# A change to a kernel

A Trainium2 kernel in Tile. Each change is traced through the code before it is run; then its result is given, and at the end why.

## The inputs

From the reference program:

~~~python
kernel_name = 'mk_macaron_d1_jaxref_r8_122c66'
~~~

The reference program's inputs, by name, type and shape:

~~~text
L0_attn_x: float32 [4, 512, 512]
L0_attn_Wq: float32 [512, 4096]
L0_attn_Wk: float32 [512, 1024]
L0_attn_Wv: float32 [512, 1024]
L0_attn_Wo: float32 [4096, 512]
L0_attn_bo: float32 [512]
L0_ffn_Wq: float32 [64, 512]
L0_ffn_Wr: float32 [48, 64]
L0_ffn_aux_keys: float32 [128, 64]
L0_ffn_aux_values: float32 [128, 512]
L0_ffn_Wvd: float32 [32, 512]
L0_ffn_Wvu: float32 [512, 32]
L0_ffn_Wu1: float32 [128, 512]
L0_ffn_bu1: float32 [128]
L0_ffn_Wu2: float32 [1, 128]
L0_ffn_bu2: float32 [1]
L0_ffn_gate_w1: float32 []
L0_ffn_gate_bias: float32 []
L0_ffn_log_rel: float32 [128]
~~~

## The kernel

This version passes the check below.

~~~python
import math
from contextlib import ExitStack
import numpy as np
import concourse.bass as bass
import concourse.tile as tile
from concourse import mybir
from concourse.masks import make_identity
from concourse._compat import with_exitstack
F32 = mybir.dt.float32
F32R = mybir.dt.float32r
AF = mybir.ActivationFunctionType
ALU = mybir.AluOpType
AX = mybir.AxisListType
P = 128
B, T, C = 4, 512, 512
H, G, D = 32, 8, 128
REP = H // G
NT = B * T // P
TPB = T // P
NCH = C // P
BOT, RDIM, NSLOT, VB = 64, 48, 128, 32
EPS = 1e-5
NEG = -3.0e38
BIG = 3.0e38
GELU_C = 2.0 * math.sqrt(2.0 / math.pi)
QK = D ** -0.5
@with_exitstack
def block_kernel(ctx: ExitStack, tc: tile.TileContext, a: dict, out: bass.AP):
    nc = tc.nc
    V, S, PL, PE, SY = nc.vector, nc.scalar, nc.gpsimd, nc.tensor, nc.sync
    cp = ctx.enter_context(tc.tile_pool(name="cp", bufs=1))
    sp = ctx.enter_context(tc.tile_pool(name="sp", bufs=2))
    pp = ctx.enter_context(tc.tile_pool(name="pp", bufs=2, space=bass.MemoryType.PSUM))
    dp = ctx.enter_context(tc.tile_pool(name="dp", bufs=1, space=bass.MemoryType.DRAM))
    S.preload_act_table_set("natural_log_exp_and_others")
    def ps(tag, bufs, name):
        return pp.tile([P, 512], F32, tag=tag, bufs=bufs, name=name)
    def ps_proj(name):
        return ps("pj", 2, name)
    def ps_t(name):
        return ps("pt", 2, name)
    def const(name, shape, src=None, dt=F32):
        t = cp.tile(shape, dt, tag=name, name=name)
        if src is not None:
            SY.dma_start(t, src)
        return t
    acc = {}
    def acc_tile(t):
        acc[t] = sp.tile([P, C], F32, tag="acc", bufs=10, name=f"acc{t}")
        return acc[t]
    x_ap = a["x"]
    def xrow(ap, t):
        return ap[t * P : (t + 1) * P, :]
    ident = const("ident", [P, P])
    make_identity(nc, ident)
    mv1 = const("mv1", [P, NT, 2])
    negm1 = const("negm1", [P, NT])
    r1 = const("r1", [P, NT])
    nv1 = const("nv1", [P, NT])
    ln1 = const("ln1", [P, NT])
    gt1 = const("gt1", [P, NT])
    mv3 = const("mv3", [P, NT, 2])
    r3 = const("r3", [P, NT])
    nv3 = const("nv3", [P, NT])
    ln3 = const("ln3", [P, NT])
    gt3 = const("gt3", [P, NT])
    def bn(x_tile, mv):
        st = sp.tile([P, 6], F32, tag="st6", bufs=3, name="st6")
        V.bn_stats(st, x_tile)
        V.bn_aggr(mv, st)
    def rstd(var, mean, r, negm, k):
        ve = sp.tile([P, k], F32, tag="ve", bufs=2, name="ve")
        y = sp.tile([P, k], F32, tag="yy", bufs=2, name="yy")
        w = sp.tile([P, k], F32, tag="yw", bufs=2, name="yw")
        V.tensor_scalar_add(ve, var, EPS)
        S.activation(y, ve, AF.Ln)
        S.activation(y, y, AF.Exp, scale=-0.5)
        V.tensor_mul(w, y, y)
        V.tensor_mul(w, w, ve)
        V.tensor_scalar(w, w, -0.5, 1.5, ALU.mult, ALU.add)
        V.tensor_mul(r, y, w)
        V.tensor_scalar_mul(negm, mean, -1.0)
    for t in range(NT):
        xt = acc_tile(t) if t < 2 * TPB else sp.tile([P, C], F32, tag="xl", bufs=2, name=f"xs{t}")
        SY.dma_start(xt, xrow(x_ap, t))
        bn(xt, mv1[:, t, :])
        if t % 4 == 3:
            s = slice(t - 3, t + 1)
            rstd(mv1[:, s, 1], mv1[:, s, 0], r1[:, s], negm1[:, s], 4)
    fw = const("fw", [P, NCH, 192], a["fw"])
    wr = const("wr", [RDIM, BOT], a["wr"])
    wrt = const("wrt", [BOT, RDIM], a["wrt"])
    kt = const("kt", [BOT, NSLOT], a["kt"])
    lr = const("lr", [P, NSLOT], a["lr"].partition_broadcast(P))
    bu1 = const("bu1", [P, P], a["bu1"].partition_broadcast(P))
    wu2 = const("wu2", [P, P], a["wu2"].partition_broadcast(P))
    nbu2 = const("nbu2", [P, 1], a["bu2"].partition_broadcast(P))
    ngw1 = const("ngw1", [P, 1], a["gw1"].partition_broadcast(P))
    ngb = const("ngb", [P, 1], a["gb"].partition_broadcast(P))
    bo = const("bo", [P, C], a["bo"].partition_broadcast(P))
    cos = const("cos", [P, T], a["cos"])
    sin = const("sin", [P, T], a["sin"])
    mask = const("mask", [P, T], a["mask"])
    for c_ in (nbu2, ngw1, ngb):
        V.tensor_scalar_mul(c_, c_, -1.0)
    ones = const("ones", [P, P])
    V.memset(ones, 1.0 / (B * T))
    gm = const("gm", [BOT, 2 * NSLOT])
    p0 = ps_t("p_rk")
    PE.matmul(p0[:RDIM, :NSLOT], wrt, kt, start=True, stop=True)
    rkt = sp.tile([P, NSLOT], F32, tag="fs0", bufs=2, name="rkt")
    V.tensor_copy(rkt[:RDIM], p0[:RDIM, :NSLOT])
    p1 = ps_t("p_g")
    PE.matmul(p1[:BOT, :NSLOT], wr, rkt[:RDIM], start=True, stop=True)
    V.tensor_scalar_mul(gm[:, :NSLOT], p1[:BOT, :NSLOT], 1.0 / math.sqrt(RDIM))
    V.tensor_scalar_mul(gm[:, NSLOT:], kt, 1.0 / math.sqrt(BOT))
    avt = sp.tile([P, NCH, P], F32, tag="wraw", bufs=2, name="avt")
    wvd = sp.tile([P, NCH, P], F32, tag="wraw", bufs=2, name="wvd")
    SY.dma_start(avt, a["avt"])
    SY.dma_start(wvd, a["wvd"])
    v2 = const("v2", [P, P])
    p2 = ps_t("p_v2")
    for c in range(NCH):
        PE.matmul(p2[:, :P], avt[:, c, :], wvd[:, c, :], start=(c == 0), stop=(c == NCH - 1))
    V.tensor_copy(v2, p2[:, :P])
    wvu = sp.tile([P, C], F32, tag="wraw", bufs=2, name="wvu")
    SY.dma_start(wvu, a["wvu"])
    ws = const("ws", [P, C], None, F32R)
    V.tensor_scalar_mul(wvu, wvu, 0.5)
    V.tensor_copy(ws, wvu)
    for q in (32, 96):
        V.tensor_sub(ws[q : q + 32], wvu[q : q + 32], ws[q : q + 32].bitcast(F32))
    zst = {}
    def ffn_front(t, xt, negm, r, lcol, zpersist):
        h = sp.tile([P, C], F32, tag="h", bufs=2, name=f"h{t}")
        PL.tensor_scalar(h, xt, negm, r, ALU.add, ALU.mult)
        pt = ps_t(f"pht{t}")
        for c in range(NCH):
            PE.transpose(pt[:, c * P : (c + 1) * P], h[:, c * P : (c + 1) * P], ident)
        ht = sp.tile([P, NCH, P], F32, tag="ht", bufs=1, name=f"ht{t}")
        S.copy(ht.rearrange("p c t -> p (c t)"), pt)
        V.scalar_tensor_tensor(xt, h, 0.5, xt, ALU.mult, ALU.add)
        pj = ps_proj(f"pfp{t}")
        for c in range(NCH):
            PE.matmul(pj[:, :192], ht[:, c, :], fw[:, c, :], start=(c == 0), stop=(c == NCH - 1))
        q = sp.tile([P, BOT], F32, tag="fq", bufs=1, name=f"fq{t}")
        S.copy(q, pj[:, :BOT])
        xg = sp.tile([P, P], F32, tag="xg", bufs=2, name=f"xg{t}")
        V.tensor_add(xg, pj[:, BOT:192], bu1)
        pq = ps_t(f"pq{t}")
        PE.transpose(pq[:BOT, :P], q, ident)
        qt = sp.tile([BOT, P], F32, tag="fqt", bufs=1, name=f"fqt{t}")
        S.copy(qt, pq[:BOT, :P])
        pr = ps_t(f"pr{t}")
        PE.matmul(pr[:, : 2 * NSLOT], qt, gm, start=True, stop=True)
        ra = sp.tile([P, 2, NSLOT], F32, tag="ra", bufs=2, name=f"ra{t}")
        V.tensor_add(
            ra,
            pr[:, : 2 * NSLOT].rearrange("p (a n) -> p a n", a=2),
            lr.unsqueeze(1).broadcast_to([P, 2, NSLOT]),
        )
        m8 = sp.tile([P, 8], F32, tag="m8", bufs=2, name=f"m8{t}")
        rp = sp.tile([P, NSLOT], F32, tag="fs0", bufs=2, name=f"rp{t}")
        V.max(m8, ra[:, 0, :])
        V.match_replace(rp, m8, ra[:, 0, :], NEG)
        V.tensor_tensor(rp, rp, ra[:, 0, :], ALU.is_equal)
        V.scalar_tensor_tensor(rp, rp, NEG, ra[:, 1, :], ALU.mult, ALU.add)
        mx = sp.tile([P, 1], F32, tag="mx", bufs=3, name=f"mx{t}")
        V.tensor_reduce(mx, rp, AX.X, ALU.max, negate=True)
        l = sp.tile([P, 1], F32, tag="fl", bufs=3, name=f"fl{t}")
        S.activation(rp, rp, AF.Exp, bias=mx, accum_out=l)
        V.reciprocal(l, l)
        V.tensor_scalar_mul(rp, rp, l)
        pw = ps_t(f"pw{t}")
        PE.transpose(pw[:, :P], rp, ident)
        wt = sp.tile([P, P], F32, tag="wt", bufs=1, name=f"wt{t}")
        S.copy(wt, pw[:, :P])
        pz = ps_t(f"pz{t}")
        PE.matmul(pz[:, :P], v2, wt, start=True, stop=True)
        if zpersist and t >= 2 * TPB:
            z = cp.tile([P, P], F32R, tag=f"z{t}", name=f"z{t}")
        else:
            z = sp.tile([P, P], F32R, tag="zt", bufs=4, name=f"zt{t}")
        S.copy(z, pz[:, :P])
        V.tensor_sub(z[64:128], pz[64:128, :P], z[64:128].bitcast(F32))
        zst[t] = z
        if zpersist and t < 2 * TPB:
            SY.dma_start(xrow(z_d, t), z.bitcast(F32))
        g1 = sp.tile([P, P], F32, tag="g1", bufs=2, name=f"g1{t}")
        S.activation(g1, xg, AF.Square)
        PL.tensor_scalar(g1, g1, 0.044715, 1.0, ALU.mult, ALU.add)
        PL.tensor_mul(g1, g1, xg)
        PL.tensor_scalar(g1, g1, BIG, -54.0, ALU.min, ALU.max)
        S.activation(g1, g1, AF.Exp, scale=-GELU_C)
        PL.tensor_mul(xg, xg, wu2)
        V.tensor_scalar_add(g1, g1, 1.0)
        V.reciprocal(g1, g1)
        g2 = sp.tile([P, P], F32, tag="g2", bufs=1, name=f"g2{t}")
        V.tensor_tensor_reduce(
            out=g2, in0=g1, in1=xg, scale=1.0, scalar=0.0, op0=ALU.mult, op1=ALU.add, accum_out=lcol
        )
    def logvar(var, r, nv):
        vh = sp.tile([P, NT], F32, tag="lv0", bufs=1, name="vh")
        w = sp.tile([P, NT], F32, tag="lv1", bufs=1, name="lvw")
        d = sp.tile([P, NT], F32, tag="lv2", bufs=1, name="lvd")
        e = sp.tile([P, NT], F32, tag="lv3", bufs=1, name="lve")
        V.tensor_mul(vh, r, r)
        V.tensor_mul(vh, vh, var)
        V.tensor_scalar_add(w, vh, 1.0)
        V.tensor_scalar_add(d, w, -1.0)
        S.activation(w, w, AF.Ln)
        V.tensor_scalar(e, d, 0.0, None, ALU.is_equal)
        V.tensor_scalar_max(d, d, 1e-30)
        V.reciprocal(d, d)
        V.tensor_mul(d, d, w)
        V.tensor_add(d, d, e)
        V.tensor_mul(d, d, vh)
        s = sp.tile([P, 1], F32, tag="lvs", bufs=1, name="lvs")
        V.tensor_reduce(s, d, AX.X, ALU.add)
        pm = ps_t("pmean")
        PE.matmul(pm[:, :1], ones, s, start=True, stop=True)
        V.tensor_scalar_add(s, pm[:, :1], 1e-6)
        V.reciprocal(s, s)
        V.tensor_scalar(nv, d, s, 0.5, ALU.mult, ALU.mult)
    def gate(lcols, nv, g, k):
        e = sp.tile([P, k], F32, tag="ge", bufs=2, name="ge")
        V.tensor_scalar(e, lcols, nbu2, -80.0, ALU.subtract, ALU.max)
        S.activation(e, e, AF.Exp, scale=-1.0)
        V.tensor_scalar_add(e, e, 1.0)
        V.reciprocal(e, e)
        V.scalar_tensor_tensor(e, e, 2.5, nv, ALU.mult, ALU.add)
        V.tensor_scalar(e, e, 0.0, 5.0, ALU.max, ALU.min)
        V.tensor_scalar(e, e, -0.5, 1.0 / 1.5, ALU.add, ALU.mult)
        V.tensor_scalar(e, e, 0.0, 1.0, ALU.max, ALU.min)
        V.tensor_scalar(e, e, ngw1, ngb, ALU.mult, ALU.add)
        V.tensor_scalar_min(e, e, 80.0)
        S.activation(e, e, AF.Exp)
        V.tensor_scalar_add(e, e, 1.0)
        V.reciprocal(e, e)
        V.scalar_tensor_tensor(g, e, 0.05, e, ALU.is_ge, ALU.mult)
    def ffn_back(t, xt, gcol):
        po = ps_t(f"pfo{t}")
        PE.matmul(po, zst[t], ws, start=True, stop=True)
        V.scalar_tensor_tensor(xt, po, gcol, xt, ALU.mult, ALU.add)
    xh, xl = {}, {}
    def ln2(t):
        xt = acc[t]
        mv = sp.tile([P, 2], F32, tag="mv2", bufs=2, name=f"mv2{t}")
        bn(xt, mv)
        rr = sp.tile([P, 2], F32, tag="rr2", bufs=2, name=f"rr2{t}")
        rstd(mv[:, 1:2], mv[:, 0:1], rr[:, 0:1], rr[:, 1:2], 1)
        h = sp.tile([P, C], F32, tag="h", bufs=2, name=f"xn{t}")
        PL.tensor_scalar(h, xt, rr[:, 1:2], rr[:, 0:1], ALU.add, ALU.mult)
        PL.tensor_add(xt, xt, bo)
        k = t // 2
        if t % 2 == 0:
            xh[k] = sp.tile([P, NCH, 256], F32R, tag="xh", bufs=4, name=f"xh{k}")
            xl[k] = sp.tile([P, NCH, 256], F32R, tag="xl_", bufs=4, name=f"xl{k}")
        pt = ps_t(f"pxt{t}")
        for c in range(NCH):
            PE.transpose(pt[:, c * P : (c + 1) * P], h[:, c * P : (c + 1) * P], ident)
        pv = pt.rearrange("p (c t) -> p c t", c=NCH)
        o = (t % 2) * P
        S.copy(xh[k][:, :, o : o + P], pv)
        V.tensor_sub(xl[k][:, :, o : o + P], pv, xh[k][:, :, o : o + P].bitcast(F32))
    def split_w(src, tag, bufs, name):
        raw = sp.tile([P, 512], F32, tag="wraw", bufs=2, name=f"raw_{name}")
        SY.dma_start(raw, src)
        w = sp.tile([P, 2, 512], F32R, tag=tag, bufs=bufs, name=name)
        S.copy(w[:, 0, :], raw)
        PL.tensor_sub(w[:, 1, :], raw, w[:, 0, :].bitcast(F32))
        return w
    W = {}
    def load_w(key):
        hf, kind, g, r = key
        nm = f"w{kind}{hf}_{g}_{r}"
        if kind == "k":
            W[key] = split_w(a["wk"][g], "wkv", 2, nm)
        elif kind == "v":
            W[key] = split_w(a["wv"][g], "wkv", 2, nm)
        elif kind == "q":
            W[key] = split_w(a["wq"][g * REP + r], "wq", 4, nm)
        else:
            W[key] = split_w(a["wo"][g * REP + r], "wo", 5, nm)
    def proj(dst, w, k):
        for c in range(NCH):
            wh = w[:, 0, c * P : (c + 1) * P]
            wl = w[:, 1, c * P : (c + 1) * P]
            PE.matmul(dst, wh, xh[k][:, c, :], start=(c == 0), stop=False)
            PE.matmul(dst, wh, xl[k][:, c, :], start=False, stop=False)
            PE.matmul(dst, wl, xh[k][:, c, :], start=False, stop=(c == NCH - 1))
    def rope(pq, ct, st, shape, hi, lo, name):
        t1 = sp.tile([P, 512], F32, tag="rt1", bufs=1, name=f"t1{name}")
        rr = sp.tile([P, 512], F32, tag="rt2", bufs=3, name=f"rr{name}")
        def v(x, o=0, n=P):
            x = x[o : o + n]
            return x.rearrange("p (u t) -> p u t", u=shape) if shape > 1 else x
        def tb(x, o=0, n=P):
            x = x[o : o + n]
            return x.unsqueeze(1).broadcast_to([n, shape, 512 // shape]) if shape > 1 else x
        V.tensor_mul(v(t1), v(pq), tb(ct))
        V.tensor_mul(v(rr, 0, 64), v(pq, 64, 64), tb(st, 64, 64))
        V.tensor_mul(v(rr, 64, 64), v(pq, 0, 64), tb(st, 0, 64))
        PL.tensor_add(rr, rr, t1)
        S.copy(hi, rr)
        PL.tensor_sub(lo, rr, hi.bitcast(F32))
        return rr
    KV = {}
    QQ = {}
    def kv_proj(hf, g, b):
        nm = f"{hf}_{g}_{b}"
        pk = ps_proj(f"pk{nm}")
        for p in range(2):
            proj(pk[:, p * 256 : (p + 1) * 256], W[(hf, "k", g, 0)], b * 2 + p)
        kk = sp.tile([P, 2, 512], F32R, tag="kk", bufs=2, name=f"kk{nm}")
        kr = rope(pk, cos, sin, 1, kk[:, 0, :], kk[:, 1, :], f"k{nm}")
        pv = ps_proj(f"pv{nm}")
        for p in range(2):
            proj(pv[:, p * 256 : (p + 1) * 256], W[(hf, "v", g, 0)], b * 2 + p)
        vt = sp.tile([P, 512], F32, tag="vt", bufs=1, name=f"vt{nm}")
        S.copy(vt, pv)
        pt = ps_t(f"pvt{nm}")
        for j in range(TPB):
            PE.transpose(pt[:, j * P : (j + 1) * P], vt[:, j * P : (j + 1) * P], ident)
        vv = sp.tile([P, 2, 512], F32R, tag="vv", bufs=2, name=f"vv{nm}")
        S.copy(vv[:, 0, :], pt)
        V.tensor_sub(vv[:, 1, :], pt, vv[:, 0, :].bitcast(F32))
        KV[(g, b)] = (kk, vv, kr)
    def q_proj(hf, g, b, p):
        nm = f"{hf}_{g}_{b}_{p}"
        qs = []
        for u in range(2):
            pq = ps_proj(f"pq{nm}_{u}")
            for w in range(2):
                proj(pq[:, w * 256 : (w + 1) * 256], W[(hf, "q", g, 2 * u + w)], b * 2 + p)
            qq = sp.tile([P, 2, 512], F32R, tag="qq", bufs=3, name=f"qq{nm}_{u}")
            rr = rope(
                pq,
                cos[:, p * 256 : (p + 1) * 256],
                sin[:, p * 256 : (p + 1) * 256],
                2,
                qq[:, 0, :],
                qq[:, 1, :],
                f"q{nm}_{u}",
            )
            qs.append((qq, rr))
        QQ[(g, b, p)] = qs
    PP = {}
    def part_a(hf, g, b, i):
        kk, vv, kr = KV[(g, b)]
        n = (i + 1) * P
        pr = []
        for r in range(REP):
            qq, rr = QQ[(g, b, i // 2)][r // 2]
            o = (r % 2) * 256 + (i % 2) * P
            s = ps("psc", 2, f"s{hf}{g}{b}{i}{r}")
            if i == 0:
                PE.matmul(s[:, :n], rr[:, o : o + P], kr[:, :n], start=True, stop=True)
            else:
                PE.matmul(s[:, :n], qq[:, 0, o : o + P], kk[:, 0, :n], start=True, stop=False)
                PE.matmul(s[:, :n], qq[:, 0, o : o + P], kk[:, 1, :n], start=False, stop=False)
                PE.matmul(s[:, :n], qq[:, 1, o : o + P], kk[:, 0, :n], start=False, stop=True)
            pb = sp.tile([P, 512], F32, tag="pb", bufs=5, name=f"pb{hf}{g}{b}{i}{r}")
            mx = sp.tile([P, 2], F32, tag="amx", bufs=6, name=f"mx{hf}{g}{b}{i}{r}")
            V.tensor_tensor_reduce(
                out=pb[:, :n],
                in0=s[:, :n],
                in1=mask[:, T - n :],
                scale=-QK,
                scalar=BIG,
                op0=ALU.add,
                op1=ALU.min,
                accum_out=mx[:, 0:1],
            )
            S.activation(
                pb[:, :n], pb[:, :n], AF.Exp, scale=-1.0, bias=mx[:, 0:1], accum_out=mx[:, 1:2]
            )
            V.reciprocal(mx[:, 1:2], mx[:, 1:2])
            PL.tensor_scalar(pb[:, :n], pb[:, :n], mx[:, 1:2], 1.0, ALU.mult, ALU.mult)
            pr.append(pb)
        PP[(g, b, i)] = pr
    def part_b(hf, g, b, i):
        kk, vv, kr = KV[(g, b)]
        pr = PP.pop((g, b, i))
        nm = f"{hf}{g}{b}{i}"
        po = ps("po", 1, f"po{nm}")
        for j in range(i + 1):
            pt = ps_t(f"ppt{nm}{j}")
            for r in range(REP):
                PE.transpose(pt[:, r * P : (r + 1) * P], pr[r][:, j * P : (j + 1) * P], ident)
            tt = sp.tile([P, 2, 512], F32R, tag="tt", bufs=3, name=f"tt{nm}{j}")
            S.copy(tt[:, 0, :], pt)
            V.tensor_sub(tt[:, 1, :], pt, tt[:, 0, :].bitcast(F32))
            vh = vv[:, 0, j * P : (j + 1) * P]
            vl = vv[:, 1, j * P : (j + 1) * P]
            PE.matmul(po, vh, tt[:, 0, :], start=(j == 0), stop=False)
            PE.matmul(po, vl, tt[:, 0, :], start=False, stop=False)
            PE.matmul(po, vh, tt[:, 1, :], start=False, stop=(j == i))
        ot = sp.tile([P, 2, 512], F32R, tag="ot", bufs=1, name=f"ot{nm}")
        S.copy(ot[:, 0, :], po)
        V.tensor_sub(ot[:, 1, :], po, ot[:, 0, :].bitcast(F32))
        return ot
    def part_c(hf, g, b, i, ot):
        py = ps("py", 1, f"py{hf}{g}{b}{i}")
        for r in range(REP):
            w = W[(hf, "o", g, r)]
            oh = ot[:, 0, r * P : (r + 1) * P]
            ol = ot[:, 1, r * P : (r + 1) * P]
            PE.matmul(py, oh, w[:, 0, :], start=(r == 0), stop=False)
            PE.matmul(py, oh, w[:, 1, :], start=False, stop=False)
            PE.matmul(py, ol, w[:, 0, :], start=False, stop=(r == REP - 1))
        xt = acc[b * TPB + i]
        V.tensor_add(xt, py, xt)
    x1_d = dp.tile([B * T, C], F32, tag="x1d", name="x1d")
    z_d = dp.tile([2 * TPB * P, P], F32, tag="zd", name="z_d")
    base_d = dp.tile([B * T, C], F32, tag="based", name="based")
    logvar(mv1[:, :, 1], r1, nv1)
    def ffn1_acc(b):
        for t in range(b * TPB, (b + 1) * TPB):
            ffn_front(t, acc[t], negm1[:, t : t + 1], r1[:, t : t + 1], ln1[:, t : t + 1], False)
        s = slice(b * TPB, (b + 1) * TPB)
        gate(ln1[:, s], nv1[:, s], gt1[:, s], TPB)
        for t in range(b * TPB, (b + 1) * TPB):
            ffn_back(t, acc[t], gt1[:, t : t + 1])
    def ffn1_spill(k):
        ts_ = []
        for t in (2 * k, 2 * k + 1):
            xt = sp.tile([P, C], F32, tag="xl", bufs=2, name=f"xf{t}")
            SY.dma_start(xt, xrow(x_ap, t))
            ffn_front(t, xt, negm1[:, t : t + 1], r1[:, t : t + 1], ln1[:, t : t + 1], False)
            ts_.append((t, xt))
        s = slice(2 * k, 2 * k + 2)
        gate(ln1[:, s], nv1[:, s], gt1[:, s], 2)
        for t, xt in ts_:
            ffn_back(t, xt, gt1[:, t : t + 1])
            SY.dma_start(xrow(x1_d, t), xt)
    def load_x1(t):
        xt = acc_tile(t)
        SY.dma_start(xt, xrow(x1_d, t))
        ln2(t)
    def ffn3(t, spill):
        xt = acc[t]
        bn(xt, mv3[:, t, :])
        nm = sp.tile([P, 1], F32, tag="nm3", bufs=2, name=f"nm3{t}")
        rstd(mv3[:, t, 1:2], mv3[:, t, 0:1], r3[:, t : t + 1], nm, 1)
        ffn_front(t, xt, nm, r3[:, t : t + 1], ln3[:, t : t + 1], True)
        if spill:
            SY.dma_start(xrow(base_d, t), xt)
    units = []
    for hf in range(2):
        for g in range(G):
            for b in (2 * hf, 2 * hf + 1):
                for i in range(TPB):
                    units.append((hf, g, b, i))
    def wkeys(hf, g):
        ks = [(hf, "k", g, 0), (hf, "v", g, 0)]
        ks += [(hf, "q", g, r) for r in range(REP)]
        ks += [(hf, "o", g, r) for r in range(REP)]
        return ks
    groups = [(hf, g) for hf in range(2) for g in range(G)]
    wq_list = []
    for hg in groups:
        wq_list += wkeys(*hg)
    wpos = [0]
    def load_until(n):
        while wpos[0] < min(n, len(wq_list)):
            load_w(wq_list[wpos[0]])
            wpos[0] += 1
    ffn1_acc(0)
    for t in range(TPB):
        ln2(t)
    load_until(10)
    def pre(n):
        hf, g, b, i = units[n]
        if i == 0:
            kv_proj(hf, g, b)
        if i % 2 == 0:
            q_proj(hf, g, b, i // 2)
    def extra(n):
        hf, g, b, i = units[n]
        if hf == 0:
            if g == 0 and b == 0 and i == 1:
                ffn1_acc(1)
                for t in range(TPB, 2 * TPB):
                    ln2(t)
            if 1 <= g <= 4 and b == 0 and i == 1:
                ffn1_spill(2 * TPB // 2 + g - 1)
            if g == 7 and b == 1:
                ffn3(i, True)
                for t in ((8, 9), (10,), (11,), ())[i]:
                    load_x1(t)
        else:
            if g == 0 and b == 2:
                ffn3(TPB + i, True)
                for t in ((12, 13), (14,), (15,), ())[i]:
                    load_x1(t)
            if g == 7 and b == 3:
                ffn3(2 * TPB + i, False)
    pre(0)
    part_a(*units[0])
    for n in range(len(units)):
        if n + 1 < len(units):
            pre(n + 1)
            part_a(*units[n + 1])
        gi, within = divmod(n, 8)
        load_until(10 * gi + 10 + (10 * within) // 7)
        ot = part_b(*units[n])
        extra(n)
        part_c(*units[n], ot)
    for t in range(3 * TPB, NT):
        ffn3(t, False)
    logvar(mv3[:, :, 1], r3, nv3)
    gate(ln3, nv3, gt3, NT)
    for t in range(2 * TPB):
        acc_tile(t)
    for t in list(range(2 * TPB, NT)) + list(range(2 * TPB)):
        xt = acc[t]
        if t < 2 * TPB:
            SY.dma_start(xt, xrow(base_d, t))
            z = sp.tile([P, P], F32R, tag="zt", bufs=4, name=f"zr{t}")
            zr = sp.tile([P, P], F32, tag="wt", bufs=1, name=f"zf{t}")
            SY.dma_start(zr, xrow(z_d, t))
            V.tensor_copy(z, zr)
            zst[t] = z
        ffn_back(t, xt, gt3[:, t : t + 1])
        SY.dma_start(xrow(out, t), xt)
def _tables():
    f = (np.float32(1.0) / np.power(
        np.float64(10000.0), (np.arange(0, D, 2, dtype=np.float32) / np.float32(D)).astype(np.float64)
    ).astype(np.float32)).astype(np.float32)
    ang = (np.arange(T, dtype=np.float32)[None, :] * f[:, None]).astype(np.float32).astype(np.float64)
    c, s = np.cos(ang).astype(np.float32), np.sin(ang).astype(np.float32)
    mask = np.zeros((P, T), np.float32)
    mask[:, T - P :] = np.where(np.arange(P)[None, :] <= np.arange(P)[:, None], 0.0, NEG)
    return np.concatenate([c, c]), np.concatenate([s, -s]), mask
def kernel(**inputs):
    import concourse.bacc as bacc
    from concourse.bass_utils import run_bass_kernel_spmd
    i = {k: np.asarray(v) for k, v in inputs.items()}
    perm = np.concatenate([np.arange(0, D, 2), np.arange(1, D, 2)])
    def heads(w, n, order):
        return w.reshape(NCH, P, n, D)[..., order].transpose(2, 1, 0, 3).reshape(n, P, NCH * D)
    def chunks(wt):
        return wt.reshape(NCH, P, wt.shape[1]).transpose(1, 0, 2)
    cos, sin, mask = _tables()
    fw = np.concatenate([chunks(i["L0_ffn_Wq"].T), chunks(i["L0_ffn_Wu1"].T)], axis=2)
    arrays = {
        "x": i["L0_attn_x"].reshape(B * T, C),
        "wq": heads(i["L0_attn_Wq"], H, perm),
        "wk": heads(i["L0_attn_Wk"], G, perm),
        "wv": heads(i["L0_attn_Wv"], G, np.arange(D)),
        "wo": i["L0_attn_Wo"].reshape(H, P, C),
        "bo": i["L0_attn_bo"].reshape(C),
        "fw": fw,
        "wr": i["L0_ffn_Wr"],
        "wrt": i["L0_ffn_Wr"].T,
        "kt": i["L0_ffn_aux_keys"].T,
        "avt": chunks(i["L0_ffn_aux_values"].T),
        "wvd": np.tile(chunks(i["L0_ffn_Wvd"].T), (1, 1, 4)),
        "wvu": np.tile(i["L0_ffn_Wvu"].T, (4, 1)),
        "bu1": i["L0_ffn_bu1"].reshape(P),
        "wu2": i["L0_ffn_Wu2"].reshape(P),
        "bu2": i["L0_ffn_bu2"].reshape(1),
        "gw1": i["L0_ffn_gate_w1"].reshape(1),
        "gb": i["L0_ffn_gate_bias"].reshape(1),
        "lr": i["L0_ffn_log_rel"].reshape(NSLOT),
        "cos": cos,
        "sin": sin,
        "mask": mask,
    }
    nc = bacc.Bacc("TRN2", target_bir_lowering=False, num_devices=1)
    feed, aps = {}, {}
    for name, arr in arrays.items():
        arr = np.ascontiguousarray(arr)
        feed[f"in_{name}_dram"] = arr
        aps[name] = nc.dram_tensor(
            f"in_{name}_dram", arr.shape, mybir.dt.from_np(arr.dtype), kind="ExternalInput"
        ).ap()
    out = nc.dram_tensor("out_0_dram", (B * T, C), F32, kind="ExternalOutput").ap()
    with tile.TileContext(nc) as tc:
        block_kernel(tc, aps, out)
    r = run_bass_kernel_spmd(nc, [feed], core_ids=[0])
    return r.results[0]["out_0_dram"].reshape(B, T, C)
~~~

## The check

Each version is built for the chip and then run in the instruction-level simulator with its race detector on. The run must end, and the outputs must be finite and agree with the reference within bounds. A version can fail by a data race, a semaphore race, a deadlock, NaN or inf, wrong values, a read of memory that it has not written, or a refusal by the build. The simulator fills memory that was never written with NaN and refuses most reads of bytes that still belong to an earlier tile. Tile gives a tile its slot at its first write; tiles of one tag take their slots in the order in which the code first writes them, while other ready work may be reordered; a deadlock over slots is found when the kernel is built.

## Change 1, to the kernel above

~~~diff
--- before.py
+++ after.py
@@ -46,7 +46,7 @@
         return t
     acc = {}
     def acc_tile(t):
-        acc[t] = sp.tile([P, C], F32, tag="acc", bufs=10, name=f"acc{t}")
+        acc[t] = sp.tile([P, C], F32, tag="acc", bufs=9, name=f"acc{t}")
         return acc[t]
     x_ap = a["x"]
     def xrow(ap, t):
@@ -81,7 +81,7 @@
         V.tensor_mul(r, y, w)
         V.tensor_scalar_mul(negm, mean, -1.0)
     for t in range(NT):
-        xt = acc_tile(t) if t < 2 * TPB else sp.tile([P, C], F32, tag="xl", bufs=2, name=f"xs{t}")
+        xt = acc_tile(t) if t < 2 * TPB else sp.tile([P, C], F32, tag="h", bufs=3, name=f"xs{t}")
         SY.dma_start(xt, xrow(x_ap, t))
         bn(xt, mv1[:, t, :])
         if t % 4 == 3:
@@ -132,7 +132,7 @@
         V.tensor_sub(ws[q : q + 32], wvu[q : q + 32], ws[q : q + 32].bitcast(F32))
     zst = {}
     def ffn_front(t, xt, negm, r, lcol, zpersist):
-        h = sp.tile([P, C], F32, tag="h", bufs=2, name=f"h{t}")
+        h = sp.tile([P, C], F32, tag="h", bufs=3, name=f"h{t}")
         PL.tensor_scalar(h, xt, negm, r, ALU.add, ALU.mult)
         pt = ps_t(f"pht{t}")
         for c in range(NCH):
@@ -177,14 +177,14 @@
         S.copy(wt, pw[:, :P])
         pz = ps_t(f"pz{t}")
         PE.matmul(pz[:, :P], v2, wt, start=True, stop=True)
-        if zpersist and t >= 2 * TPB:
+        if zpersist and t >= 3 * TPB:
             z = cp.tile([P, P], F32R, tag=f"z{t}", name=f"z{t}")
         else:
             z = sp.tile([P, P], F32R, tag="zt", bufs=4, name=f"zt{t}")
         S.copy(z, pz[:, :P])
         V.tensor_sub(z[64:128], pz[64:128, :P], z[64:128].bitcast(F32))
         zst[t] = z
-        if zpersist and t < 2 * TPB:
+        if zpersist and t < 3 * TPB:
             SY.dma_start(xrow(z_d, t), z.bitcast(F32))
         g1 = sp.tile([P, P], F32, tag="g1", bufs=2, name=f"g1{t}")
         S.activation(g1, xg, AF.Square)
@@ -249,7 +249,7 @@
         bn(xt, mv)
         rr = sp.tile([P, 2], F32, tag="rr2", bufs=2, name=f"rr2{t}")
         rstd(mv[:, 1:2], mv[:, 0:1], rr[:, 0:1], rr[:, 1:2], 1)
-        h = sp.tile([P, C], F32, tag="h", bufs=2, name=f"xn{t}")
+        h = sp.tile([P, C], F32, tag="h", bufs=3, name=f"xn{t}")
         PL.tensor_scalar(h, xt, rr[:, 1:2], rr[:, 0:1], ALU.add, ALU.mult)
         PL.tensor_add(xt, xt, bo)
         k = t // 2
@@ -281,7 +281,7 @@
         elif kind == "q":
             W[key] = split_w(a["wq"][g * REP + r], "wq", 4, nm)
         else:
-            W[key] = split_w(a["wo"][g * REP + r], "wo", 5, nm)
+            W[key] = split_w(a["wo"][g * REP + r], "wo", 4, nm)
     def proj(dst, w, k):
         for c in range(NCH):
             wh = w[:, 0, c * P : (c + 1) * P]
@@ -290,8 +290,8 @@
             PE.matmul(dst, wh, xl[k][:, c, :], start=False, stop=False)
             PE.matmul(dst, wl, xh[k][:, c, :], start=False, stop=(c == NCH - 1))
     def rope(pq, ct, st, shape, hi, lo, name):
-        t1 = sp.tile([P, 512], F32, tag="rt1", bufs=1, name=f"t1{name}")
-        rr = sp.tile([P, 512], F32, tag="rt2", bufs=3, name=f"rr{name}")
+        t1 = sp.tile([P, 512], F32, tag="rt", bufs=5, name=f"t1{name}")
+        rr = sp.tile([P, 512], F32, tag="rt", bufs=5, name=f"rr{name}")
         def v(x, o=0, n=P):
             x = x[o : o + n]
             return x.rearrange("p (u t) -> p u t", u=shape) if shape > 1 else x
@@ -317,7 +317,7 @@
         pv = ps_proj(f"pv{nm}")
         for p in range(2):
             proj(pv[:, p * 256 : (p + 1) * 256], W[(hf, "v", g, 0)], b * 2 + p)
-        vt = sp.tile([P, 512], F32, tag="vt", bufs=1, name=f"vt{nm}")
+        vt = sp.tile([P, 512], F32, tag="rt", bufs=5, name=f"vt{nm}")
         S.copy(vt, pv)
         pt = ps_t(f"pvt{nm}")
         for j in range(TPB):
@@ -333,7 +333,7 @@
             pq = ps_proj(f"pq{nm}_{u}")
             for w in range(2):
                 proj(pq[:, w * 256 : (w + 1) * 256], W[(hf, "q", g, 2 * u + w)], b * 2 + p)
-            qq = sp.tile([P, 2, 512], F32R, tag="qq", bufs=3, name=f"qq{nm}_{u}")
+            qq = sp.tile([P, 2, 512], F32R, tag="qq", bufs=4, name=f"qq{nm}_{u}")
             rr = rope(
                 pq,
                 cos[:, p * 256 : (p + 1) * 256],
@@ -360,7 +360,7 @@
                 PE.matmul(s[:, :n], qq[:, 0, o : o + P], kk[:, 0, :n], start=True, stop=False)
                 PE.matmul(s[:, :n], qq[:, 0, o : o + P], kk[:, 1, :n], start=False, stop=False)
                 PE.matmul(s[:, :n], qq[:, 1, o : o + P], kk[:, 0, :n], start=False, stop=True)
-            pb = sp.tile([P, 512], F32, tag="pb", bufs=5, name=f"pb{hf}{g}{b}{i}{r}")
+            pb = sp.tile([P, 512], F32, tag="pb", bufs=8, name=f"pb{hf}{g}{b}{i}{r}")
             mx = sp.tile([P, 2], F32, tag="amx", bufs=6, name=f"mx{hf}{g}{b}{i}{r}")
             V.tensor_tensor_reduce(
                 out=pb[:, :n],
@@ -412,7 +412,7 @@
         xt = acc[b * TPB + i]
         V.tensor_add(xt, py, xt)
     x1_d = dp.tile([B * T, C], F32, tag="x1d", name="x1d")
-    z_d = dp.tile([2 * TPB * P, P], F32, tag="zd", name="z_d")
+    z_d = dp.tile([3 * TPB * P, P], F32, tag="zd", name="z_d")
     base_d = dp.tile([B * T, C], F32, tag="based", name="based")
     logvar(mv1[:, :, 1], r1, nv1)
     def ffn1_acc(b):
@@ -425,7 +425,7 @@
     def ffn1_spill(k):
         ts_ = []
         for t in (2 * k, 2 * k + 1):
-            xt = sp.tile([P, C], F32, tag="xl", bufs=2, name=f"xf{t}")
+            xt = sp.tile([P, C], F32, tag="h", bufs=3, name=f"xf{t}")
             SY.dma_start(xt, xrow(x_ap, t))
             ffn_front(t, xt, negm1[:, t : t + 1], r1[:, t : t + 1], ln1[:, t : t + 1], False)
             ts_.append((t, xt))
@@ -487,7 +487,7 @@
                 ffn1_spill(2 * TPB // 2 + g - 1)
             if g == 7 and b == 1:
                 ffn3(i, True)
-                for t in ((8, 9), (10,), (11,), ())[i]:
+                for t in ((8,), (9, 10), (11,), ())[i]:
                     load_x1(t)
         else:
             if g == 0 and b == 2:
@@ -499,8 +499,11 @@
     pre(0)
     part_a(*units[0])
     for n in range(len(units)):
+        if n == 0:
+            pre(1)
+        if n + 2 < len(units):
+            pre(n + 2)
         if n + 1 < len(units):
-            pre(n + 1)
             part_a(*units[n + 1])
         gi, within = divmod(n, 8)
         load_until(10 * gi + 10 + (10 * within) // 7)
@@ -511,12 +514,13 @@
         ffn3(t, False)
     logvar(mv3[:, :, 1], r3, nv3)
     gate(ln3, nv3, gt3, NT)
-    for t in range(2 * TPB):
-        acc_tile(t)
     for t in list(range(2 * TPB, NT)) + list(range(2 * TPB)):
+        if t < 2 * TPB:
+            acc_tile(t)
         xt = acc[t]
         if t < 2 * TPB:
             SY.dma_start(xt, xrow(base_d, t))
+        if t < 3 * TPB:
             z = sp.tile([P, P], F32R, tag="zt", bufs=4, name=f"zr{t}")
             zr = sp.tile([P, P], F32, tag="wt", bufs=1, name=f"zf{t}")
             SY.dma_start(zr, xrow(z_d, t))
~~~

### Trace

1. The diff, in order.
- `acc`: bufs 10 to 9.
- Stats loop: tiles 8..15 move from tag `xl` to `h`, with `h` bufs 3.
- `ffn_front` and `ln2`: `h` bufs 3.
- `zpersist` threshold moves from 2*TPB=8 to 3*TPB=12, for the persistent tile and for the DRAM spill.
- `wo` bufs 5 to 4.
- `rt1` (1), `rt2` (3) and `vt` (1) merge into `rt` with 5.
- `qq` 3 to 4; `pb` 5 to 8.
- `z_d` grows to 1536 rows.
- `ffn1_spill`: `xl` to `h`.
- `load_x1` schedule in half 0: (8,),(9,10),(11,),().
- Main loop: `pre` runs two units ahead.
- Tail: `acc_tile(t)` moves into the loop; z is reloaded for t<12.

2. SBUF bytes per partition. `acc` -2048. `xl` (2x2048) removed, `h` +2048: -2048. z8..z11 leave `cp`: -4x512 = -2048. `wo` (4096 each): -4096. `rt` is 5x2048, the same as 1+3+1. `qq` +4096. `pb` +3x2048 = +6144. Sum: -10240+10240 = 0. Space equals that of the passing version.

3. Tag `h` inside `ffn1_spill(k)`. Three slots. Order of first writes: xf(t), h(t), xf(t+1), h(t+1). xf(t) lives until its x1_d DMA, after the gate, which needs both tiles' lcol. xf(t) takes slot 0, h(t) slot 1, xf(t+1) slot 2. h(t+1) needs a slot: h(t) is last read by `V.scalar_tensor_tensor(xt, h, 0.5, xt...)` and the transposes, which depend on nothing later, so slot 1 frees. No cycle. The next `h` user is a later `ln2` or the next spill, whose writes follow the store of xf. In the stats loop each tile is freed after `bn`, so three slots rotate.

4. Tag `acc` with 9. Initial 0..7 use 8 slots. Are they released in time? Half 0, g=7, b=1: at i=0, `extra` runs before part_c. `ffn3(0, True)` works on acc[0] and stores base_d; b=0's part_c units are all done by then, so acc0 frees. `load_x1(8)` takes the ninth slot (8 live+1). i=1: ffn3(1), then 9 and 10: acc0 and acc1 free, two slots. i=2: ffn3(2), then 11 into acc2's. i=3: ffn3(3), none. Live: 4..7 plus 8..11 = 8, one free. Half 1, g=0, b=2: i=0: ffn3(4), load 12, 13: one free slot plus acc4's = two. i=1: ffn3(5), load 14; i=2: ffn3(6), load 15. i=3: ffn3(7). Are acc4..7 complete by then? Group (0,7) ended, b=1's part_c all done before n=64. Closed.

5. `ln2` timing against `pre`. Now pre(n+2) runs before `extra(n)`. kv_proj(0,0,1) belongs to unit 4, whose `pre` is issued at n=2. It reads xh[2], xh[3], written by ln2(4..7) in extra(1), traced at n=1. Earlier, so present. Half 1: unit 64 = (1,0,2,0). pre(64) is issued at n=62. It reads xh[4] and xh[5] (b*2+p = 4, 5), with t=8..11. n=60 is (0,7,1,0): loads 8; n=61: 9, 10; n=62 (i=2): loads 11 in extra(62). But pre(64) stands ahead of extra(62) in iteration n=62.

6. What does pre(64) do at n=62? `i == 0`, so kv_proj(1,7→g 0,2) runs: `for p in range(2): proj(..., b * 2 + p)` with k=4 and 5. xh[5] was created at t=10 (t%2==0) in extra(61), and its columns 0..127 were written by `S.copy(xh[k][:, :, o : o + P], pv)` with o=0. Columns 128..255 are written by ln2(11) with o=128 in extra(62), traced after pre(64). proj reads `xh[k][:, c, :]`, all 256 columns. So is the read ahead of the write?

7. Check the iteration order at n=62: `pre(n + 2)` → part_a(63) → load_until → part_b(62) → `extra(62)`. Which units hold i? units: 8 per (hf,g), so n=56 is (0,7,0,0), 60 is (0,7,1,0), 62 has i=2. `((8,), (9, 10), (11,), ())[2]` = (11,). Confirmed: load_x1(11) is traced after kv_proj(1,0,2). In the old code pre(64) ran at n=63, after extra(62).

8. Does the read see unwritten bytes? Tile derives dependencies from access history in traced order; the read by the matmul precedes ln2(11)'s write, so it has no RAW on it. xh tag bufs 4: xh[4] takes the slot of xh[0], xh[5] that of xh[1]. xh[5]'s new tile has only half its columns written; the other half still has the bytes of xh[1], an earlier tile in that slot. The simulator refuses most reads of bytes belonging to an earlier tile. Same for xl[5].

9. Could an early refusal occur elsewhere? xh[0] slot reuse: last reader of xh[0] is group 7's q_proj for b=0, done well before; xh[1] likewise. At half 1's later part: kv_proj(1,0,3) is unit 68, pre at n=66 (i=2); reads xh[6], xh[7], t=12..15. Loads: n=64: 12, 13; n=65: 14; n=66: 15 in extra(66). pre(68) at n=66 precedes extra(66). The same gap: xh[7] columns 128..255 unwritten at that point. So two instances.

10. Weights under the new prefetch. pre(8) at n=6 reads W of group 1: k, v, and q r=0..3. load_until at n=5 reaches 10+50//7 = 17, so keys 10..16, that is k, v, four q and one o. All present by then. `wq` bufs 4: group 0's q last read by pre(6) at n=4. At n=1: 11 (k), n=2: 12 (v), n=3: 14 (q0, q1), n=4: 15 (q2), n=5: 17 (q3, o0). At n=3 q0 wants group 0's q0 slot, whose last reader pre(6) is traced at n=4. Is that a cycle? The copy into it waits for release; PE work of pre(6) needs none of that copy. But the Scalar copy in order ahead of pre(6)'s Scalar `S.copy(hi, rr)`: a scheduler may reorder ready work, and the slot wait is on matmuls only. The same-tag order holds and nothing of pre(6) needs wq(1). The raw `wraw` slots stay held by it until then: two slots, q0 and q1, no user in between. In the old code pre(6) ran at n=5, later still, so this spacing is looser now. `wo` with 4: o0 of group 1 first written at n=5, waiting on part_c(7) reading group 0's o0; q3 precedes it, n=6 loads o1, n=7 o2, o3. part_c(5..7) needs only group 0's, so it closes.

11. KV and rotating tags. `kk`/`vv` bufs 2: pre(8) at n=6 needs the slot of unit 0..3's KV, last used by part_b(3). `rt`, 5 slots, per kv_proj: t1, rr(kr), vt; kr is held until part_a i==0 of its unit. rr of q is held until part_a with i==0. At pre(4) at n=2: t1, kr, vt, then t1, rr, t1, rr: live kr, rr, rr plus temporaries, at most 4. It closes. `qq` 4 slots: pairs for p=0, p=1 alternate, with pre(n+2) for even i; part_a(n+1) is still reading the previous pair, so two pairs live. Fits. `pb` 8 holds two units.

12. Tail: zr reload for t 8..11 reads z_d rows below 1536, written by ffn3 with zpersist for t<12. `zt` 4 slots rotates; `acc_tile` after an output store frees slots. Closes.

13. Weighing: the certain fault is kv_proj(1,0,2) reading xh[5] columns 128..255 before ln2(11) has written them, on every schedule, with the second instance after it. The forecast is a refused read of stale or unwritten bytes.

Verdict before the run: it reads memory that it has not written, or goes out of bounds (chance of passing: 4 in 100).

### Result

The version read memory that it had not written, or went out of bounds.

~~~text
RuntimeError: Attempt to read data for sbuf tensor xh5_10737 (id: 1620) accessed memory that's potentially conflicting with
  - xh1_628 (line 257, id: 169)
~~~

## Trying a fix

Steps 7 to 9 already found this fault: `xh5_10737` (id 1620) is the `xh[5]` of `kv_proj(1,0,2)`, and `xh1_628` (line 257, id 169) is the earlier tile in its slot. Tiles 11 and 15 must be loaded one unit earlier, which keeps the two-unit prefetch.

~~~diff
--- before.py
+++ after.py
@@ -487,11 +487,13 @@
                 ffn1_spill(2 * TPB // 2 + g - 1)
             if g == 7 and b == 1:
-                ffn3(i, True)
-                for t in ((8,), (9, 10), (11,), ())[i]:
+                for t in ((0,), (1, 2), (3,), ())[i]:
+                    ffn3(t, True)
+                for t in ((8,), (9, 10, 11), (), ())[i]:
                     load_x1(t)
         else:
             if g == 0 and b == 2:
-                ffn3(TPB + i, True)
-                for t in ((12, 13), (14,), (15,), ())[i]:
+                for t in ((4,), (5, 6), (7,), ())[i]:
+                    ffn3(t, True)
+                for t in ((12, 13), (14, 15), (), ())[i]:
                     load_x1(t)
             if g == 7 and b == 3:
~~~

Tile 11 is now written in `extra(61)`, before `pre(64)` at n=62, and tile 15 in `extra(65)`, before `pre(68)` at n=66. The risk is `acc` with 9 slots. `ffn3(2)` and `ffn3(6)` move forward too, so live tiles go 9, 9, 8 in half 0 and 9, 9, 8 in half 1. Their `part_c` additions are traced by n=59 and n=63. No space is added; a later hidden fault remains possible. Chance of passing: 87 in 100.

The patched version passed the check.

The run confirms that the patched version passes, though it was not run on a chip. It cures the fault and keeps the two-unit prefetch, at the price of bunching `ffn3` and the loads at i=1. The hunk for tile 15 was not tested alone. The cause's "must be loaded one unit earlier" is too strong: calling `pre(n + 2)` after `extra(n)` would also order them. The forecast's "9, 9, 8 in half 0" is 8, 9, 8: `ffn3(0)` frees one.

## Why change 1 failed

Rule, from Tile's taking of dependencies in traced order: a read traced before a write never waits for that write; the write waits for the read. In the passing kernel `pre(64)` ran at n=63, after `extra(62)`, so the read waited.

A chip would be harmed too, by the code: the K and V of tile 11 would be projected from old columns. Not run on a chip.

The trace in hindsight. Steps 6 and 7 decided it, and the message bears out step 8's pair of tiles. Step 9's second instance recounts correctly, but no run shows it by itself; the patched version lacks it, since tile 15 loads at n=65. Step 3 has a false line, "The next `h` user is a later `ln2` or the next spill": after the spill at g=4 it is `ffn_front`, through `ffn3(0)`, which changes nothing. The byte sum of step 2 and the load counts of step 10 (11, 12, 14, 15, 17) recount. A run-time message shows that the build found no slot cycle and refused no space for the failing version.

To carry over. When a prefetch such as `pre(n + 2)` is moved ahead of a step that fills its inputs, recompute for each batch or half boundary the iteration in which the last input tile is written, here tiles 11 and 15, against the first read that covers it. Where both fall in one iteration, as `pre(64)` and `extra(62)` do at n=62, compare their order inside it.
